# A change to a kernel

A Trainium2 kernel in raw Bass. Each change is traced through the code before it is run; then its result is given, and at the end why.

## The inputs

From the reference program:

~~~python
kernel_name = 'mk_flamingo_gated_d4_seqx_r8_d970b9'
~~~

The reference program's inputs, by name, type and shape:

~~~text
x: float32 [4, 256, 256]
ctx_512: float32 [4, 256, 64]
g_xattn: float32 [4]
g_ffn: float32 [4]
L0_xattn_Wq: float32 [64, 64]
L0_xattn_Wk: float32 [64, 64]
L0_xattn_gamma_raw: float32 []
L0_ffn_gate_w: float32 [16, 256]
L0_ffn_w13: float32 [16, 352, 256]
L0_ffn_w2: float32 [16, 256, 176]
L0_ffn_sw13: float32 [704, 256]
L0_ffn_sw2: float32 [256, 352]
L1_xattn_Wq: float32 [2048, 256]
L1_xattn_w_kc_q: float32 [16, 128, 192]
L1_xattn_w_kc_kv: float32 [16, 128, 64]
L1_xattn_W_qr: float32 [16, 192, 64]
L1_xattn_W_kr: float32 [16, 64, 64]
L1_xattn_Wo: float32 [256, 2048]
L1_ffn_w1: float32 [704, 256]
L1_ffn_w2: float32 [704, 256]
L1_ffn_w3: float32 [256, 704]
L2_xattn_Wc: float32 [256, 256]
L2_xattn_bc: float32 [256]
L2_ffn_W_base: float32 [256, 256]
L2_ffn_b_base: float32 [256]
L2_ffn_W_router: float32 [8, 256]
L2_ffn_A_w: float32 [8, 8, 256]
L2_ffn_B_w: float32 [8, 256, 8]
L3_xattn_Wq: float32 [256, 256]
L3_xattn_Wkv_expand: float32 [512, 64]
L3_xattn_Wout: float32 [256, 256]
L3_ffn_Wr: float32 [256, 8]
L3_ffn_br: float32 [8]
L3_ffn_Wd: float32 [8, 256, 16]
L3_ffn_bd: float32 [8, 16]
L3_ffn_Wu: float32 [8, 16, 256]
L3_ffn_bu: float32 [8, 256]
~~~

## The kernel

This version passes the check below. Parts that the changes do not touch are left out, as marked.

~~~python
from contextlib import ExitStack
import concourse.bass as bass
from concourse import mybir
F32 = mybir.dt.float32
BF16 = mybir.dt.bfloat16
ACT = mybir.ActivationFunctionType
ALU = mybir.AluOpType
AX = mybir.AxisListType.X
P = 128
NB = 4
S = 256
D = 256
TILES = NB * S // P
NH = 16
DC = 64
TOPK = int(S * 0.3)
E0, I0, K0 = 16, 176, 6
F0 = E0 * I0 + 2 * I0
CH0 = -(-F0 // P)
PAIRS0 = -(-CH0 // 2)
# ... lines 21 to 28 left out
ROUNDS = 2 * NB
PAIRS = NH // 2
ITEMS = ROUNDS * PAIRS
FOLD_AT = 3
ROUNDS_AT = {1: (0, 1), 2: (2, 3), 3: (4, 5), 4: (6,), 5: (7,), 6: (8,), 7: (9,)}
GRAPH_AT = 9
TURN_AT = 11
PHASES = ["moe", "latent", "ternary", "late"]
FILLS = {
    "moe": {0: 7, 1: 6, 2: 7, 3: 6, 4: 7, 5: 6, 6: 1},
# ... lines 39 to 44 left out
def normalised():
    order = []
    for b in range(NB):
        order += [("graph", b), ("moe", b)]
    order += [("latent", b) for b in range(NB)] + [("ternary", b) for b in range(NB)] + [("late", 0)]
    for n in range(ROUNDS + 1):
        if n + 1 < ROUNDS:
            order.append(("late", n + 1))
        if n:
            order.append(("job", n))
    return order
NORMALISED = normalised()
def after_moe(b):
    return NORMALISED.index(("moe", b + 1) if b + 1 < NB else ("latent", 0))
PAIRS1 = NH // 2
ITEMS1 = NB * PAIRS1
# ... lines 61 to 67 stand in the diff
        if n < ITEMS1:
            order.append((4, "t", n // PAIRS1, n % PAIRS1))
        if 1 <= n <= ITEMS1:
            order.append((6, "o", (n - 1) // PAIRS1, (n - 1) % PAIRS1))
        if n + 2 < ITEMS1:
            order.append((2 * (n % 2), "s", (n + 2) // PAIRS1, (n + 2) % PAIRS1))
        if n % PAIRS1 == TURN1_AT and n // PAIRS1 + 1 < NB:
            order.append((6, "turn", n // PAIRS1 + 1, 0))
        if n + Q_AHEAD < ITEMS1:
            order.append((6, "q", (n + Q_AHEAD) // PAIRS1, n % PAIRS1))
        if n >= 2 and (n - 2) % PAIRS1 == 0:
            order.append((7, "y", (n - 2) // PAIRS1, 0))
    return order
# ... lines 81 to 83 left out
def late_fills():
    order = [(0, "s", 0, 0), (2, "s", 0, 1)]
    for n in range(ITEMS + 1):
        r, p = n // PAIRS, n % PAIRS
        ahead = r + 1 < ROUNDS
        if n + 2 < ITEMS:
            order.append((2 * (n % 2), "s", (n + 2) // PAIRS, (n + 2) % PAIRS))
        if p == 0 and ahead:
            order.append((7, "turn", r + 1, 0))
        if p == 1 and r:
            order.append((7, "den", r - 1, 0))
        if p == 2 and ahead and causal(r + 1):
            order.append((7, "q", r + 1, 0))
        if p == 3 and ahead and causal(r + 1):
            order.append((7, "k", r + 1, 0))
        if p == 5 and r:
            order.append((7, "job_turn", r, 0))
        if p == 6 and r:
            order.append((7, "job_down", r, 0))
        if n < ITEMS:
            order += [(4, "t", r, p), (5, "tb", r, p)]
        if n and (n - 1) % 4 == 3:
            order.append((6, "o", (n - 1) // PAIRS, (n - 1) % PAIRS // 4))
        if p == 1 and r > 1:
            order.append((7, "job_mixed", r - 1, 0))
        if p == 2 and r:
            order.append((7, "y", r - 1, 0))
        if p == 3 and r > 1:
            order.append((7, "job_y", r - 1, 0))
        if p == 4 and ahead and causal(r + 1):
            order.append((7, "v", r + 1, 0))
        if p == 7:
            order.append((7, "den_turn", r, 0))
# ... lines 117 to 134 stand in the diff
            for bank, what, b, k in latent_fills() if phase == "latent" else late_fills():
                banks[bank].append((phase, what, b, k))
        else:
            for bank, n in FILLS[phase].items():
                banks[bank] += [(phase, b, k) for b in range(NB) for k in range(n)]
    return banks
BANK_FILLS = all_fills()
def fills_before(phase, bank):
    for n, key in enumerate(BANK_FILLS[bank]):
# ... lines 144 to 148 left out
def fill_at(phase, what, b, k=0):
    for bank, keys in BANK_FILLS.items():
        if (phase, what, b, k) in keys:
            return bank, keys.index((phase, what, b, k)) + 1
    raise KeyError((phase, what, b, k))
def build(nc, a, out):
    with ExitStack() as ctx:
# ... lines 156 to 159 left out
        PS = ctx.enter_context(nc.psum_tensor("PS", [P, 8, 512], F32))
# ... lines 161 to 169 left out
        ident = sb("ident", [P, P])
        identb = sb("identb", [P, P], BF16)
        ones = sb("ones", [P, P])
        gates = sb("gates", [P, 9])
        TG = sb("TG", [P, 9])
        CA = sb("CA", [P, 4])
        ctxT = sb("ctxT", [DC + 1, NB * S])
        W_g = sb("W_g", [P, 2, F0])
        W_u = sb("W_u", [P, 2, F0])
        W_d = sb("W_d", [P, CH0, D])
        W_r = sb("W_r", [P, 2, E0])
        sel_e = sb("sel_e", [P, F0], BF16)
# ... lines 182 to 196 left out
        NW = sb("NW", [P, 2, NH * DC])
        PM = sb("PM", [P, NH // 2, D])
        ropeN = sb("ropeN", [P, 2, 2, DC])
        VV = sb("VV", [P, TILES, 2 * DC])
# ... lines 201 to 217 left out
        FG = NH // 4
# ... lines 219 to 233 left out
        fold_b = sb("fold_b", [96, 4, 2, DC])
        fold_c = sb("fold_c", [P, 4, DC])
        wqk0 = sb("wqk0", [DC, 2, DC])
        qk0 = areas(W_d_flat, 0)(DC, 2, NB * S)
        mlp_w = sb("mlp_w", [P, 4 * H1 + CH1 * D])
        cut = areas(mlp_w, 0)
        sim = [cut(P, 2, S) for _ in range(NB)]
# ... lines 241 to 272 left out
        QM = [cut(P, 2, 2, S) for _ in range(2)]
# ... lines 274 to 285 left out
        ctxN = sb("ctxN", [P, TILES, DC])
        ctxNs = sb("ctxNs", [P, TILES, DC])
        r1, r2 = sb("r1", [P, 2 * DC]), sb("r2", [P, 2 * DC])
        filled = [sem(f"bank_filled{k}") for k in range(8)]
        drained = [sem(f"bank_drained{k}") for k in range(8)]
        consts_set = sem("consts_set")
        ident_ready = sem("ident_ready")
        context_loaded = sem("context_loaded")
        first_loaded = sem("first_loaded")
        fold_loaded = [sem(f"fold_loaded{n}") for n in range(2)]
        down_loaded = sem("down_loaded")
        router_loaded = sem("router_loaded")
        sel_loaded = sem("sel_loaded")
# ... lines 299 to 305 left out
        gates_ready = sem("gates_ready")
        qk_filled, qk_copied = sem("qk_filled"), sem("qk_copied")
        sim_filled, sim_scaled, sg_ready = sem("sim_filled"), sem("sim_scaled"), sem("sg_ready")
# ... lines 309 to 325 left out
        def next_no(phase, b):
            return NORMALISED.index((phase, 0)) + b + 1
        N_FIRST = 3
        @block.sync
        def _(sp):
            xv = a["x"].rearrange("(t p) d -> p t d", p=P)
            sp.dma_start(wqk0[:, :, :], a["wqk0"]).then_inc(context_loaded, 16)
            sp.dma_start(ctxT[0:DC, :], a["ctxT"]).then_inc(context_loaded, 16)
            sp.dma_start(ident[:, :], a["ident"]).then_inc(first_loaded, 16)
            sp.dma_start(gates[:, :], a["gates"]).then_inc(first_loaded, 16)
            sp.dma_start(X[:, :, :], xv).then_inc(first_loaded, 16)
            def fold_group(n):
# ... lines 338 to 364 stand in the diff
            sp.dma_start(w3[:, 0:full, :], a["w3T"][0:full * P, :].rearrange("(c p) d -> p c d", p=P)) \
                .then_inc(mlp_loaded, 16)
            sp.dma_start(w3[0:H1 - full * P, full, :], a["w3T"][full * P:H1, :]).then_inc(mlp_loaded, 16)
            sp.wait_ge(filled[6], fill("moe", 6, NB - 1, 0))
            for dst, name in ((half_rows, "half_rows"), (KG, "keys_2"), (VG, "values_2"), (wo_2, "wo_2"),
# ... lines 370 to 373 left out
                sp.dma_start(dst, a[name]).then_inc(late_loaded, 16)
            ov = out.rearrange("(t p) d -> p t d", p=P)
            for b in range(NB):
                bank, value = fill_at("late", "job_y", NB + 1 + b)
                sp.wait_ge(drained[bank], value)
                sp.dma_start(ov[:, 2 * b:2 * b + 2, :], X[:, 2 * b:2 * b + 2, :]).then_inc(stored, 16)
            sp.wait_ge(stored, 16 * NB)
        LATE = 16 * 19
        @block.gpsimd
        def _(pool):
# ... lines 384 to 396 left out
            for b in range(NB):
# ... lines 398 to 402 left out
                for e in range(2):
                    pool.tensor_tensor(VV[:, own, e * DC:(e + 1) * DC], halves[0], halves[1], ALU.add) \
# ... lines 405 to 408 left out
            def prepare(phase):
                def body(b, p, nb):
                    rstd(next_no(phase, b))
                return body
            for b in range(NB):
                rstd(next_no("latent", b))
            pool.wait_ge(filled[6], fill("moe", 6, NB - 1, 0))
# ... lines 416 to 418 left out
            for k, (w, c) in enumerate(((w12[:, 0:2, :], 0), (w12[:, 2:4, :], 1), (w3[:, 0:5, :], 2),
# ... lines 420 to 428 left out
                pool.tensor_tensor(wf, wf, less[0:parts, 0:n], ALU.subtract).then_inc(ternary_ready, 1)
                pool.wait_ge(ternary_ready, 3 * k + 3)
            pairs(pool, prepare("ternary"))
            for n in range(NORMALISED.index(("late", 1)), len(NORMALISED)):
# ... lines 433 to 451 stand in the diff
                    act.wait_ge(masked, b)
                act.activation(sg, sim[b], ACT.Tanh, scale=0.5).then_inc(sg_ready, 1)
            def evacuate(phase, what, b, k, *copies):
                bank, value = fill_at(phase, what, b, k)
                act.wait_ge(filled[bank], value)
                for dst, src in copies:
# ... lines 458 to 476 stand in the diff
                for i in range(2):
                    last = act.activation(EX[:, i, :], PS[:, 7, i * E0:(i + 1) * E0], ACT.Exp,
                                          bias=NMAX[:, i:i + 1], accum_out=Z[:, i:i + 1])
                last.then_inc(drained[7], 1)
                for c in range(PAIRS0):
                    g = c % 2
                    act.wait_ge(filled[g], fill("moe", g, b, c // 2))
                    if c >= 2:
                        act.wait_ge(drained[g], fill("moe", g, b, c // 2 - 1))
                    else:
                        act.wait_ge(drained[g], fill("moe", g, b, -1))
                    if c == PAIRS0 - 1:
                        act.activation(tanh_g[0:F0 % P, g, 0:S], PS[0:F0 % P, g, 0:S], ACT.Tanh, scale=0.5) \
                            .then_inc(tanh_ready, 1)
                    else:
                        act.activation(tanh_g[:, g, :], PS[:, g, :], ACT.Tanh, scale=0.5) \
                            .then_inc(tanh_ready, 1)
                    if c == 1:
                        evacuate("moe", "combine", b, 0, (CT[p][:, :], PS[:, 7, 0:P].bitcast(BF16)))
# ... lines 496 to 503 stand in the diff
                bank, _ = fill_at("latent", "kr", j)
                evacuate("latent", "kr", j, 0, (KR[:, 2 * j * S:(2 * j + 2) * S], PS[:, bank, :]))
            def query_out(m):
                b, i = m // PAIRS1, m % PAIRS1
                bank, _ = fill_at("latent", "q", b, i)
                evacuate("latent", "q", b, i, (qT1[:, m % (2 * PAIRS1), :], PS[:, bank, 0:S]))
            def latent_turned(b):
                bank, value = fill_at("latent", "turn", b)
                xt_out(value, (b + 1) % 2, bank)
            def exponents(n):
                act.wait_ge(row_max, n + 1)
                if n >= 2:
                    bank, value = fill_at("latent", "t", (n - 2) // PAIRS1, (n - 2) % PAIRS1)
# ... lines 517 to 525 left out
            def turned_out(n):
                if n >= 2:
                    bank, value = fill_at("latent", "o", (n - 2) // PAIRS1, (n - 2) % PAIRS1)
                    act.wait_ge(filled[bank], value)
                evacuate("latent", "t", n // PAIRS1, n % PAIRS1,
                         (PT[:, n % 2, :].rearrange("p (e s) -> p e s", e=2), PS[:, 4:6, :]))
            def outputs_out(n):
                evacuate("latent", "o", n // PAIRS1, n % PAIRS1, (OT1[:, n % 2, :], PS[:, 6, 0:S]))
# ... lines 534 to 555 left out
            def ternary(b, p, nb):
                for k in range(CH1):
# ... lines 558 to 563 left out
                    act.activation(tanh_g[0:m, k % 2, 0:S], PS[0:m, k % 3, 0:S], ACT.Tanh, scale=0.5) \
# ... lines 565 to 567 left out
            def masked_out(r, source):
                for e in range(2):
                    last = act.activation(QM[r % 2][:, e, :, :], source, ACT.Copy, scale=half_rows[:, e:e + 1])
                return last
            def late_queries(r):
                what = "q" if causal(r) else "turn"
# ... lines 574 to 658 left out
        def _(dve):
# ... lines 660 to 665 left out
            def start(at_):
                done[0], done[1] = at_, 0
# ... lines 668 to 681 left out
            def stats(b):
                link(dve.bn_stats(BN[:, 0, :], X[:, b * 2, :]))
                link(dve.bn_stats(BN[:, 1, :], X[:, b * 2 + 1, :]))
                part()
                dve.bn_aggr(MV[:, 0, :], BN[:, 0, :])
                dve.bn_aggr(MV[:, 1, :], BN[:, 1, :]).then_inc(mv_ready, 1)
            def normalise(n, b, used, bank=7):
                dve.wait_ge(rstd_ready, n + 1)
                if used is not None:
                    dve.wait_ge(filled[bank], used)
                for i in range(2):
                    last = dve.tensor_scalar(XN[:, i, :], X[:, b * 2 + i, :], MV[:, i, 0:1], RS[:, i:i + 1],
                                             ALU.subtract, ALU.mult)
                last.then_inc(xn_ready, 1)
# ... lines 696 to 701 left out
            for dst, value in ((neg_half[:, :], -0.5), (eps[:, :], 1e-5), (ones[:, :], 1.0),
                               (ctxT[DC:DC + 1, :], 1.0), (SC[:, :, :], LOW), (LG[:, :, :], LOW), (CM[:, :, :], 0.5),
                               (HW[:, :, :], 0.0), (WT[:, :], 0.0), (C3[:, :, :], 0.0)):
                last = dve.memset(dst, value)
            last.then_inc(consts_set, 1)
            rounds = (TOPK - 1) // 8
            def graph_round(b, r):
                if r == 0:
                    dve.wait_ge(sim_scaled, b + 1)
                cur = sim[b] if r == 0 else work
                for i in range(2):
                    last = dve.max(g8[:, i, :], cur[:, i, :])
                link(last)
                if r < rounds:
                    for i in range(2):
                        last = dve.match_replace(work[:, i, :], g8[:, i, :], cur[:, i, :], LOW)
                    link(last)
            def graph_mask(b):
# ... lines 720 to 722 left out
                for i in range(2):
                    last = dve.scalar_tensor_tensor(AM[:, i, :], sim[b][:, i, :], g8[:, i, kth:kth + 1],
                                                    sg[:, i, :], ALU.is_ge, ALU.mult)
                last.then_inc(masked, 1)
                dve.wait_ge(masked, b + 1)
            def graph_norm(b):
                n = NORMALISED.index(("graph", b))
                normalise(n, b, fill_at("moe", "turn", b - 2)[1] if b else None)
                dve.wait_ge(xn_ready, n + 1)
# ... lines 732 to 738 stand in the diff
                dve.wait_ge(drained[bank], value)
                xb = X[:, 2 * b:2 * b + 2, :]
# ... lines 741 to 748 stand in the diff
            link(dve.tensor_scalar(CA[:, 3:4], TG[:, 8:9], 0.125, 0.125, ALU.mult, ALU.add))
            link(dve.tensor_tensor(CA[:, 1:2], CA[:, 3:4], TG[:, 0:1], ALU.mult))
# ... lines 751 to 759 stand in the diff
            dve.wait_ge(consts_set, 1)
            def weight_sums():
                dve.wait_ge(mlp_loaded, 16 * 3)
                link(dve.memset(absum[:, :], 0.0))
                for k, w in enumerate((w12[:, 0:2, :], w12[:, 2:4, :], w3[:, 0:5, :])):
# ... lines 765 to 768 left out
            def thresholds():
                bank, value = fill_at("moe", "abs", 0)
                dve.wait_ge(filled[bank], value)
                dve.tensor_copy(mean_w[:, :], PS[:, bank, 0:4]).then_inc(drained[bank], 1)
                dve.wait_ge(drained[bank], value)
                link(dve.tensor_tensor(mean_w[:, 2:3], mean_w[:, 2:3], mean_w[:, 3:4], ALU.add))
# ... lines 775 to 780 stand in the diff
                dve.tensor_reduce(NMAX[:, :], PS[:, 7, 0:2 * E0].rearrange("p (a e) -> p a e", a=2), AX, ALU.max,
                                  negate=True).then_inc(nmax_ready, 1)
                dve.wait_ge(drained[bank], value)
                link(dve.reciprocal(RZ[:, :], Z[:, :]))
                for i in range(2):
# ... lines 786 to 807 left out
                for c in range(PAIRS0):
                    g, m, n = c % 2, P, 512
                    if c == PAIRS0 - 1:
                        m, n = F0 % P, S
                    dve.wait_ge(tanh_ready, b * PAIRS0 + c + 1)
                    dve.scalar_tensor_tensor(gated[0:m, 0:n], tanh_g[0:m, g, 0:n], 1.0, PS[0:m, g, 0:n],
                                             ALU.add, ALU.mult).then_inc(drained[g], 1)
                    dve.wait_ge(drained[g], fill("moe", g, b, c // 2))
                    dve.wait_ge(filled[2 + g], fill("moe", 2 + g, b, c // 2))
                    dve.tensor_tensor(hidden[0:m, 0:n], gated[0:m, 0:n], PS[0:m, 2 + g, 0:n], ALU.mult) \
                        .then_inc(drained[2 + g], 1)
                    dve.wait_ge(drained[2 + g], fill("moe", 2 + g, b, c // 2))
                    dve.wait_ge(filled[4 + g], fill("moe", 4 + g, b, c // 2))
                    if c >= 2:
                        dve.wait_ge(h_used, b * (PAIRS0 - 1) + c - 1)
                    dve.tensor_tensor(H[0:m, g, :, :].rearrange("p a s -> p (a s)")[:, 0:n], hidden[0:m, 0:n],
                                      PS[0:m, 4 + g, 0:n], ALU.mult).then_inc(drained[4 + g], 1)
                    if b + 1 < NB:
                        if c == 0:
                            stats(b + 1)
                        for r in ROUNDS_AT.get(c, ()):
                            graph_round(b + 1, r)
                        if c == 4:
                            graph_norm(b + 1)
# ... lines 832 to 837 left out
                            weight_sums()
                        if c == GRAPH_AT - 1:
                            thresholds()
                    if c == GRAPH_AT - 1:
                        stats((b + 1) % NB)
# ... lines 843 to 848 stand in the diff
                start(v_total[0])
            def sequence_end():
                v_total[0] = done[0] + done[1]
                start(v_total[0])
            def output(phase, b, gate):
# ... lines 854 to 860 left out
            def latent_maximum(n):
                bank = 2 * (n % 2)
                dve.wait_ge(filled[bank], fill_at("latent", "s", n // PAIRS1, n % PAIRS1)[1])
                dve.tensor_reduce(NM1[:, n % 2, :], PS[:, bank:bank + 2, :].rearrange("p e (i s) -> p (e i) s", i=2),
                                  AX, ALU.max, negate=True).then_inc(row_max, 1)
            def latent_scale(n):
                bank = 2 * (n % 2)
                dve.wait_ge(drained[bank], fill_at("latent", "s", n // PAIRS1, n % PAIRS1)[1])
                link(dve.reciprocal(DEN1[:, n % 2, :], DEN1[:, n % 2, :]))
# ... lines 870 to 883 stand in the diff
                b, p = n // PAIRS1, n % PAIRS1
                if n + 2 < ITEMS1:
                    latent_maximum(n + 2)
                    if p == TURN1_AT - 2 and b + 1 < NB:
                        stats((b + 2) % NB)
                    if p == TURN1_AT - 1 and b + 1 < NB:
                        latent_next(b + 1)
                    latent_scale(n + 2)
                if n >= PAIRS1 and p == 1:
                    output("latent", b - 1, TG[:, 1:2])
            sequence_end()
            def ternary(b, p, nb):
                dve.wait_ge(filled[6], fill("ternary", 6, b, -1))
                for k in range(CH1):
                    if k == 1:
                        stats(nb)
                    if k == 3:
                        normalise(next_no("ternary", b), nb, fill("ternary", 7, b, -1))
# ... lines 902 to 913 left out
            def late_norm(r):
                n = NORMALISED.index(("late", r))
                if r == 1:
                    used = fills_before("late", 7)
                else:
                    used = fill_at("late", "job_turn" if r > 2 else "turn", r - 2 if r > 2 else 1)[1]
                normalise(n, r % NB, used)
            def late_bias(r):
                dve.wait_ge(xn_ready, NORMALISED.index(("late", r)) + 1)
                add_bias(r, bc_2, TG[:, 2:3])
# ... lines 924 to 941 left out
            def inverses(r):
                bank, value = fill_at("late", "s", r, PAIRS - 1)
                dve.wait_ge(drained[bank], value)
                if r:
                    at_, turned = fill_at("late", "den_turn", r - 1)
                    dve.wait_ge(filled[at_], turned)
                dve.reciprocal(DENL[:, r % 2, :], DENL[:, r % 2, :]).then_inc(inverse_ready, 1)
            def divide(r):
                bank, value = fill_at("late", "den", r)
                dve.wait_ge(filled[bank], value)
                for c in range(2):
                    at_, turned = fill_at("late", "o", r, c)
                    dve.wait_ge(drained[at_], turned)
                dve.tensor_tensor(ON, OTR, PS[:, bank, :].rearrange("p (c s) -> p c s", c=2), ALU.mult) \
                    .then_inc(drained[bank], 1)
            def job_norm(r):
                n = NORMALISED.index(("job", r))
                what, at_ = ("turn", r + 1) if r + 1 < ROUNDS else ("job_turn", r - 1)
# ... lines 960 to 963 left out
            def job_down(r):
                kind, _ = job(r)
# ... lines 966 to 979 left out
            def job_choice(r):
                kind, _ = job(r)
# ... lines 982 to 1000 left out
            def job_weights(r):
                kind, _ = job(r)
# ... lines 1003 to 1020 left out
            def job_output(r):
# ... lines 1022 to 1025 left out
                dve.scalar_tensor_tensor(xb, PS[:, bank, :].rearrange("p (a d) -> p a d", a=2),
                                         TG[:, 6:7] if kind == "lora" else TG[:, 7:8], xb,
                                         ALU.mult, ALU.add).then_inc(drained[bank], 1)
                dve.wait_ge(drained[bank], value)
            def mixed(r):
                output("late", r, TG[:, 3:4] if causal(r) else TG[:, 2:3])
            sequence()
            late_maximum(0)
            stats(1)
            late_maximum(1)
            late_norm(1)
            add_bias(0, bc_2, TG[:, 2:3])
            late_bias(1)
            for n in range(ITEMS):
# ... lines 1040 to 1054 left out
                if p == 3 and r:
                    stats(job(r)[1])
                if p == 4 and r:
                    job_norm(r)
                if p == 5:
                    if r and job(r)[0] == "lora":
                        job_bias(r)
                    if r + 2 < ROUNDS:
                        stats((r + 2) % NB)
# ... lines 1064 to 1075 left out
            stats(NB - 1)
# ... lines 1077 to 1082 left out
        @block.tensor
        def _(pe):
            mm = pe.matmul
            pe.wait_ge(consts_set, 1)
            for k in range(8):
# ... lines 1088 to 1104 stand in the diff
                return bank
            def fold(n, k):
# ... lines 1107 to 1133 stand in the diff
                                            AM[:, i, m * P:(m + 1) * P], ident[:, :])
                last.then_inc(filled[bank], 1)
            def turn(n, drain):
                pe.wait_ge(xn_ready, n + 1)
                pe.wait_ge(drained[7], drain)
                for c in range(2):
                    for i in range(2):
                        last = pe.transpose(PS[:, 7, c * S + i * P:c * S + (i + 1) * P],
                                            XN[:, i, c * P:(c + 1) * P], ident[:, :])
# ... lines 1143 to 1153 stand in the diff
            for b in range(NB):
                p = b % 2
                begin("moe", "router", b)
                for i in range(2):
                    for c in range(2):
                        last = mm(PS[:, 7, i * E0:(i + 1) * E0], XT[p][:, c, i * P:(i + 1) * P], W_r[:, c, :],
                                  start=c == 0, stop=c == 1)
                last.then_inc(filled[7], 1)
                def chunks(c):
                    for f in range(2 * c, min(2 * c + 2, CH0)):
                        yield f, f % 2, f * P, min(P, F0 - f * P)
                def up(c):
                    for first, w in ((0, W_g), (2, W_u)):
                        k = first + c % 2
                        free("moe", k, b, c // 2)
                        for f, e, f0, m in chunks(c):
                            for d in range(2):
                                last = mm(PS[0:m, k, e * S:(e + 1) * S], w[:, d, f0:f0 + m], XT[p][:, d, :],
                                          start=d == 0, stop=d == 1)
                        last.then_inc(filled[k], 1)
                def weights(c):
                    k = 4 + c % 2
                    free("moe", k, b, c // 2)
                    if b == 0 and c == 0:
                        pe.wait_ge(sel_loaded, 16)
                    for f, e, f0, m in chunks(c):
                        last = mm(PS[0:m, k, e * S:(e + 1) * S], sel_e[:, f0:f0 + m], CT[p][:, :],
                                  start=True, stop=True)
                    last.then_inc(filled[k], 1)
                def down(c):
                    k = 4 + c % 2
                    pe.wait_ge(drained[k], fill("moe", k, b, c // 2))
                    if c == 0:
                        pe.wait_ge(down_loaded, 16 * 2)
                        free("moe", 6, b, 0)
                    for f, e, f0, m in chunks(c):
                        for i in range(2):
                            last = mm(PS[:, 6, i * D:(i + 1) * D], H[0:m, c % 2, e, i * P:(i + 1) * P],
                                      W_d[0:m, f, :], start=f == 0 and i == 0, stop=f == CH0 - 1,
                                      skip_group_check=True)
                    last.then_inc(h_used if c < PAIRS0 - 1 else filled[6], 1)
                for c in range(PAIRS0):
# ... lines 1196 to 1198 left out
                    if c == 1:
                        pe.wait_ge(comb_ready, b + 1)
                        begin("moe", "combine", b)
                        turned_w = PS[:, 7, 0:P].bitcast(BF16)
                        for i in range(2):
                            last = pe.transpose(turned_w[:, i * P:(i + 1) * P], C3[:, i, :], identb[:, :])
                        last.then_inc(filled[7], 1)
                        bank, value = fill_at("moe", "combine", b)
                        pe.wait_ge(drained[bank], value)
                    if c >= 1:
# ... lines 1209 to 1216 stand in the diff
                        pe.wait_ge(abs_ready, 1)
                        bank = begin("moe", "abs", 0)
                        mm(PS[:, bank, 0:4], ones[:, :], absum[:, :], start=True, stop=True) \
                            .then_inc(filled[bank], 1)
                    if c == TURN_AT:
                        turn(after_moe(b), fill_at("moe", "turn", b)[1] - 1)
                weights(PAIRS0 - 1)
                down(PAIRS0 - 2)
                down(PAIRS0 - 1)
            def latent_keys(j):
                if j == 0:
                    pe.wait_ge(kv_ready, 3 * NB)
                bank = begin("latent", "kr", j)
                for t in range(4):
                    last = pe.transpose(PS[:, bank, t * P:(t + 1) * P], VV[:, 4 * j + t, :], ident[:, :])
                last.then_inc(filled[bank], 1)
            def latent_turn(b):
                pe.wait_ge(xn_ready, next_no("latent", b) + 1)
                bank = begin("latent", "turn", b)
                for c in range(2):
                    for i in range(2):
                        last = pe.transpose(PS[:, bank, c * S + i * P:c * S + (i + 1) * P],
                                            XN[:, i, c * P:(c + 1) * P], ident[:, :])
                last.then_inc(filled[bank], 1)
            def latent_query(m):
                b, i = m // PAIRS1, m % PAIRS1
                if i == 0:
                    at_, turned = fill_at("latent", "turn", b - 1) if b else fill_at("moe", "turn", NB - 1)
                    pe.wait_ge(drained[at_], turned)
                bank = begin("latent", "q", b, i)
                for c in range(2):
                    last = mm(PS[:, bank, 0:S], NW[:, c, i * P:(i + 1) * P], XT[b % 2][:, c, :],
                              start=c == 0, stop=c == 1)
                last.then_inc(filled[bank], 1)
            def latent_scores(n):
                b, i = n // PAIRS1, n % PAIRS1
                if i == 0 and b % 2 == 0:
                    at_, keys = fill_at("latent", "kr", b // 2)
                    pe.wait_ge(drained[at_], keys)
                at_, query = fill_at("latent", "q", b, i)
                pe.wait_ge(drained[at_], query)
                bank = begin("latent", "s", b, i)
                for t in range(2):
                    for e in range(2):
                        rows = slice(e * DC, (e + 1) * DC)
                        last = mm(PS[:, bank + e, t * S:(t + 1) * S],
# ... lines 1263 to 1265 left out
            def latent_turned(n):
                pe.wait_ge(probs_scaled, n + 1)
                bank = begin("latent", "t", n // PAIRS1, n % PAIRS1)
                if n == 0:
                    at_, query = fill_at("latent", "q", 0, PAIRS1 - 1)
                    pe.wait_ge(drained[at_], query)
                for e in range(2):
                    for t in range(2):
                        for i in range(2):
                            col = (2 * e + i) * S + t * P
                            last = pe.transpose(PS[:, bank + e, t * S + i * P:t * S + (i + 1) * P],
                                                PR[:, n % 2, col:col + P], ident[:, :])
                last.then_inc(filled[bank], 1)
            def latent_values(n):
                b = n // PAIRS1
                at_, turned = fill_at("latent", "t", b, n % PAIRS1)
                pe.wait_ge(drained[at_], turned)
                bank = begin("latent", "o", b, n % PAIRS1)
                for t in range(2):
                    for e in range(2):
                        last = mm(PS[e * DC:(e + 1) * DC, bank, 0:S], VV[:, 2 * b + t, 0:DC],
# ... lines 1287 to 1289 left out
            def latent_output(n):
                b, i = n // PAIRS1, n % PAIRS1
                at_, values = fill_at("latent", "o", b, i)
                pe.wait_ge(drained[at_], values)
                bank, _ = fill_at("latent", "y", b)
# ... lines 1295 to 1301 left out
            for bank in (1, 3, 5):
                pe.wait_ge(drained[bank], fills_before("latent", bank))
# ... lines 1304 to 1357 left out
            def late_scores(n):
# ... lines 1359 to 1362 left out
                elif p == 0:
                    for what in ("q", "k") if causal(r) else ("turn",):
                        at_, value = fill_at("late", what, r)
                        pe.wait_ge(drained[at_], value)
# ... lines 1367 to 1381 left out
            def late_turned(n):
                r, p = n // PAIRS, n % PAIRS
                at_, value = fill_at("late", "s", r, p)
                pe.wait_ge(drained[at_], value)
# ... lines 1386 to 1397 left out
            def late_values(n):
                r, p = n // PAIRS, n % PAIRS
                c, e, tiles = heads_of(p)
                for half_ in ("t", "tb"):
                    at_, value = fill_at("late", half_, r, p)
                    pe.wait_ge(drained[at_], value)
                if p == 0 and causal(r):
                    at_, value = fill_at("late", "v", r)
                    pe.wait_ge(drained[at_], value)
                if p % 4 == 0:
                    begin("late", "o", r, c)
                for t in range(2):
                    q0 = P if causal(r) and t == 1 else 0
                    for x, j in enumerate(tiles):
# ... lines 1412 to 1414 left out
                        else:
                            at_ = h // 4 * 48 + 16 - 16 * e
# ... lines 1417 to 1424 left out
            def late_query(r):
                at_, value = fill_at("late", "turn", r)
                pe.wait_ge(drained[at_], value)
# ... lines 1428 to 1453 left out
            def denominators(r):
                at_, value = fill_at("late", "den_turn", r)
                pe.wait_ge(drained[at_], value)
# ... lines 1457 to 1460 left out
            def late_output(r):
                at_, value = fill_at("late", "den", r)
                pe.wait_ge(drained[at_], value)
# ... lines 1464 to 1472 left out
            def job_down(r):
                lora = job(r)[0] == "lora"
                at_, value = fill_at("late", "job_turn", r)
                pe.wait_ge(drained[at_], value)
# ... lines 1477 to 1484 left out
            def job_mixed(r):
                kind, _ = job(r)
# ... lines 1487 to 1493 left out
            def job_y(r):
                lora = job(r)[0] == "lora"
                at_, value = fill_at("late", "job_mixed", r)
                pe.wait_ge(drained[at_], value)
# ... lines 1498 to 1550 left out
def kernel(**inputs):
# ... lines 1552 to 1565 left out
    gates = np.concatenate([g["g_xattn"], g["g_ffn"], g["L0_xattn_gamma_raw"].reshape(1)])
# ... lines 1567 to 1581 left out
    arrays["wkq1T"] = groups(g["L1_xattn_w_kc_q"]).reshape(4, 4, P, 2, 96).transpose(0, 4, 3, 1, 2)
    arrays["wqr1T"] = groups(g["L1_xattn_W_qr"]).transpose(0, 3, 1, 2)
    arrays["wkr1T"] = groups(g["L1_xattn_W_kr"]).transpose(0, 3, 1, 2)
    arrays["wkv1"] = groups(g["L1_xattn_w_kc_kv"]).transpose(0, 2, 1, 3)
# ... lines 1586 to 1606 left out
    scale = np.zeros((P, 2), f32)
# ... lines 1608 to 1642 left out
~~~

## The check

Each version is built for the chip and then run in the instruction-level simulator with its race detector on. The run must end, and the outputs must be finite and agree with the reference within bounds. A version can fail by a data race, a semaphore race, a deadlock, NaN or inf, wrong values, a read of memory that it has not written, or a refusal by the build. The simulator fills memory that was never written with NaN and refuses most reads of bytes that still belong to an earlier tile.

## Change 1, to the kernel above

~~~diff
--- before.py
+++ after.py
@@ -61,7 +61,7 @@
 Q_AHEAD = PAIRS1
 TURN1_AT = 4
 def latent_fills():
-    order = [(6, "kr", 0, 0), (4, "q", 0, 0), (5, "q", 0, 1), (0, "s", 0, 0), (4, "q", 0, 2), (5, "q", 0, 3),
+    order = [(7, "kr", 0, 0), (4, "q", 0, 0), (5, "q", 0, 1), (0, "s", 0, 0), (4, "q", 0, 2), (5, "q", 0, 3),
              (2, "s", 0, 1), (7, "turn", 0, 0), (6, "kr", 1, 0)]
     order += [(4 + i % 2, "q", 0, i) for i in range(4, PAIRS1)]
     for n in range(ITEMS1 + 2):
@@ -117,18 +117,27 @@
     order += [(7, "den", ROUNDS - 1, 0), (7, "job_mixed", ROUNDS - 1, 0), (7, "job_y", ROUNDS - 1, 0), (7, "y", ROUNDS - 1, 0)]
     order += [(7, "job_" + step, ROUNDS, 0) for step in ("turn", "down", "mixed", "y")]
     return order
+START_FOLDS = [(0, 0), (0, 1), (0, 2), (0, 3), (1, 0), (1, 3), (1, 1), (1, 2), (2, 0), (2, 3)]
+LATER_FOLDS = [(2, 1), (2, 2), (3, 0), (3, 3), (3, 1), (3, 2)]
+def fold_phase(n, k):
+    return "begin" if (n, k) in START_FOLDS else "moe"
+def graph_phase(b):
+    return "moe" if b else "begin"
 def moe_fills():
-    order = [("fold", 0, k) for k in range(3)] + [("graph", 0, 0), ("fold", 0, 3), ("turn", -1, 0)]
+    order = [("turn", -1, 0)]
     for b in range(NB):
         order += [("router", b, 0), ("combine", b, 0)]
         if b + 1 < NB:
-            order += [("fold", b + 1, k) for k in range(4)] + [("graph", b + 1, 0)]
+            order += [("fold", n, k) for n, k in (LATER_FOLDS if b == 0 else ())] + [("graph", b + 1, 0)]
         else:
             order.append(("abs", 0, 0))
         order.append(("turn", b, 0))
     return [("moe",) + key for key in order]
 def all_fills():
     banks = {k: ["start"] for k in range(8)}
+    for m, (n, k) in enumerate(START_FOLDS):
+        banks[7 - m % 2].append(("begin", "fold", n, k))
+    banks[5].append(("begin", "graph", 0, 0))
     banks[7] += moe_fills()
     for phase in PHASES:
         if phase in ("latent", "late"):
@@ -338,27 +347,31 @@
                 for dst, name in zip(fold_w[n % 2], ("wq1", "wkq1T", "wqr1T", "wkr1T", "wkv1", "wo1T")):
                     sp.dma_start(dst, a[name][n]).then_inc(fold_loaded[n % 2], 16)
             fold_group(0)
+            fold_group(1)
             sp.dma_start(W_r[:, :, :], a["w_r0"]).then_inc(router_loaded, 16)
-            for k in range(3):
+            def expert_slice(k):
                 cols = slice(k * SLICE0, (k + 1) * SLICE0 if k < 2 else F0)
                 sp.dma_start(W_g[:, :, cols], a["w_g0"][:, :, cols]).then_inc(expert_loaded[k], 16)
                 sp.dma_start(W_u[:, :, cols], a["w_u0"][:, :, cols]).then_inc(expert_loaded[k], 16)
-                if k == 0:
-                    sp.dma_start(sel_e[:, :], a["sel_e"]).then_inc(sel_loaded, 16)
-                    sp.wait_ge(sim_filled, NB)
-                    full = F0 // P
-                    sp.dma_start(W_d[:, 0:full, :], a["w_d0"][0:full * P, :].rearrange("(c p) d -> p c d", p=P)) \
-                        .then_inc(down_loaded, 16)
-                    sp.dma_start(W_d[0:F0 - full * P, full, :], a["w_d0"][full * P:F0, :]) \
-                        .then_inc(down_loaded, 16)
-            fold_group(1)
+            expert_slice(0)
+            bank, value = fill_at("begin", "fold", 0, 3)
+            sp.wait_ge(filled[bank], value)
+            fold_group(2)
+            sp.dma_start(sel_e[:, :], a["sel_e"]).then_inc(sel_loaded, 16)
+            sp.wait_ge(sim_filled, NB)
+            full = F0 // P
+            sp.dma_start(W_d[:, 0:full, :], a["w_d0"][0:full * P, :].rearrange("(c p) d -> p c d", p=P)) \
+                .then_inc(down_loaded, 16)
+            sp.dma_start(W_d[0:F0 - full * P, full, :], a["w_d0"][full * P:F0, :]).then_inc(down_loaded, 16)
+            expert_slice(1)
+            bank, value = fill_at("begin", "fold", 1, 2)
+            sp.wait_ge(filled[bank], value)
+            fold_group(3)
+            expert_slice(2)
             sp.dma_start(ctxN[:, :, :], a["ctx"].rearrange("(t p) d -> p t d", p=P)).then_inc(rope_loaded, 16)
             sp.dma_start(ctxNs[:, :, :], a["ctx_swapped"].rearrange("(t p) d -> p t d", p=P)) \
                 .then_inc(rope_loaded, 16)
             sp.dma_start(ropeN[:, :, :, :], a["ropeN"]).then_inc(rope_loaded, 16)
-            for n in range(2, FG):
-                sp.wait_ge(filled[7], fill_at("moe", "fold", n - 2, 3)[1])
-                fold_group(n)
             sp.wait_ge(graph_added, NB)
             sp.dma_start(w12[:, :, :], a["w12"]).then_inc(mlp_loaded, 16)
             full = H1 // P
@@ -433,19 +446,15 @@
                 rstd(n)
         @block.scalar
         def _(act):
-            for n in range(2):
-                for k in range(2):
-                    act.wait_ge(qk_filled, 2 * n + k + 1)
-                    act.activation(qk0[:, k, n * 512:(n + 1) * 512], PS[0:DC, 4 + 2 * k + n, :], ACT.Copy) \
-                        .then_inc(qk_copied, 1)
-                for b in (2 * n, 2 * n + 1):
-                    act.wait_ge(sim_filled, b + 1)
-                    act.activation(sim[b], PS[:, b, :].rearrange("p (a b) -> p a b", a=2), ACT.Copy, scale=0.0625) \
-                        .then_inc(sim_scaled, 1)
-            act.wait_ge(first_loaded, 16 * N_FIRST)
-            act.activation(TG[:, 0:8], gates[:, 0:8], ACT.Tanh)
-            act.activation(TG[:, 8:9], gates[:, 8:9], ACT.Tanh, scale=0.5).then_inc(gates_ready, 1)
-            act.activation(identb[:, :], ident[:, :], ACT.Copy).then_inc(ident_ready, 1)
+            def projected_out(b):
+                act.wait_ge(qk_filled, b + 1)
+                act.activation(qk0[:, :, b * S:(b + 1) * S],
+                               PS[0:DC, 4 + b % 2, :].rearrange("p (k s) -> p k s", k=2), ACT.Copy) \
+                    .then_inc(qk_copied, 1)
+            def similarity_out(b):
+                act.wait_ge(sim_filled, b + 1)
+                act.activation(sim[b], PS[:, b, :].rearrange("p (a b) -> p a b", a=2), ACT.Copy, scale=0.0625) \
+                    .then_inc(sim_scaled, 1)
             def edge_gates(b):
                 act.wait_ge(sim_scaled, b + 1)
                 if b:
@@ -458,19 +467,33 @@
                     last = act.activation(dst, src, ACT.Copy)
                 last.then_inc(drained[bank], 1)
             def fold_out(n, k):
-                dst, src = [(fold_b[:, :, :, :], PS[0:96, 7, :].rearrange("p (h c d) -> p h c d", h=4, c=2)),
-                            (fold_c[:, :, :], PS[:, 7, 0:4 * DC].rearrange("p (h d) -> p h d", h=4)),
-                            (NW[:, :, 4 * n * DC:(4 * n + 4) * DC], PS[:, 7, :].rearrange("p (c n) -> p c n", c=2)),
-                            (PM[:, 2 * n:2 * n + 2, :], PS[:, 7, :].rearrange("p (h d) -> p h d", h=2))][k]
-                evacuate("moe", "fold", n, k, (dst, src))
+                bank, _ = fill_at(fold_phase(n, k), "fold", n, k)
+                dst, src = [(fold_b[:, :, :, :], PS[0:96, bank, :].rearrange("p (h c d) -> p h c d", h=4, c=2)),
+                            (fold_c[:, :, :], PS[:, bank, 0:4 * DC].rearrange("p (h d) -> p h d", h=4)),
+                            (NW[:, :, 4 * n * DC:(4 * n + 4) * DC],
+                             PS[:, bank, :].rearrange("p (c n) -> p c n", c=2)),
+                            (PM[:, 2 * n:2 * n + 2, :], PS[:, bank, :].rearrange("p (h d) -> p h d", h=2))][k]
+                evacuate(fold_phase(n, k), "fold", n, k, (dst, src))
+            projected_out(0)
+            similarity_out(0)
+            act.wait_ge(first_loaded, 16 * N_FIRST)
+            act.activation(TG[:, 0:8], gates[:, 0:8], ACT.Tanh)
+            act.activation(TG[:, 8:9], gates[:, 8:9], ACT.Tanh, scale=0.5).then_inc(gates_ready, 1)
+            for b in range(1, NB):
+                projected_out(b)
+                fold_out(0, b - 1)
+                similarity_out(b)
+            act.activation(identb[:, :], ident[:, :], ACT.Copy).then_inc(ident_ready, 1)
+            fold_out(0, 3)
             edge_gates(0)
-            for k in range(4):
-                fold_out(0, k)
+            for n, k in START_FOLDS[4:9]:
+                fold_out(n, k)
             def xt_out(value, p, bank=7):
                 act.wait_ge(filled[bank], value)
                 act.activation(XT[p][:, :, :], PS[:, bank, :].rearrange("p (c s) -> p c s", c=2), ACT.Copy) \
                     .then_inc(drained[bank], 1)
             xt_out(fill_at("moe", "turn", -1)[1], 0)
+            fold_out(*START_FOLDS[9])
             for b in range(NB):
                 p = b % 2
                 act.wait_ge(nmax_ready, b + 1)
@@ -496,8 +519,8 @@
                     if b + 1 < NB:
                         if c == 2:
                             edge_gates(b + 1)
-                        if FOLD_AT <= c < FOLD_AT + 4:
-                            fold_out(b + 1, c - FOLD_AT)
+                        if b == 0 and 0 <= c - FOLD_AT < len(LATER_FOLDS):
+                            fold_out(*LATER_FOLDS[c - FOLD_AT])
                     if c == TURN_AT:
                         xt_out(fill_at("moe", "turn", b)[1], 1 - p)
             def keys_out(j):
@@ -732,7 +755,7 @@
                 xb = X[:, 2 * b:2 * b + 2, :]
                 link(dve.scalar_tensor_tensor(xb, XN[:, :, :], CA[:, 0:1], xb, ALU.mult, ALU.add))
             def graph_add(b):
-                bank, value = fill_at("moe", "graph", b)
+                bank, value = fill_at(graph_phase(b), "graph", b)
                 dve.wait_ge(filled[bank], value)
                 dve.tensor_tensor(S2, AM, PS[:, bank, :].rearrange("p (a s) -> p a s", a=2), ALU.add) \
                     .then_inc(drained[bank], 1)
@@ -741,8 +764,7 @@
                 dve.scalar_tensor_tensor(xb, S2, CA[:, 1:2], xb, ALU.mult, ALU.add).then_inc(graph_added, 1)
                 dve.wait_ge(graph_added, b + 1)
             start(0)
-            for r in range(rounds):
-                graph_round(0, r)
+            graph_round(0, 0)
             dve.wait_ge(gates_ready, 1)
             link(dve.tensor_scalar(CA[:, 2:3], TG[:, 8:9], -0.5, 0.5, ALU.mult, ALU.add))
             link(dve.tensor_tensor(CA[:, 0:1], CA[:, 2:3], TG[:, 0:1], ALU.mult))
@@ -751,9 +773,12 @@
             link(dve.tensor_scalar(CA[:, 2:3], TG[:, 5:6], 0.5, None, ALU.mult))
             dve.wait_ge(first_loaded, 16 * N_FIRST)
             stats(0)
-            graph_round(0, rounds)
+            graph_round(0, 1)
+            graph_round(0, 2)
+            graph_norm(0)
+            for r in range(3, rounds + 1):
+                graph_round(0, r)
             graph_mask(0)
-            graph_norm(0)
             graph_add(0)
             stats(0)
             normalise(1, 0, None)
@@ -775,6 +800,9 @@
                 link(dve.tensor_scalar(mean_w[:, 0:3], mean_w[:, 0:3], 1.0 / (H1 * D), 1e-8, ALU.mult, ALU.add))
                 dve.tensor_scalar(thr[:, 0, :], mean_w[:, 0:3], 0.5, None, ALU.mult)
                 dve.tensor_scalar(thr[:, 1, :], mean_w[:, 0:3], -0.5, None, ALU.mult).then_inc(thr_ready, 1)
+            def latent_next(b):
+                bank, used = fill_at("latent", "turn", b - 1) if b else fill_at("moe", "turn", NB - 1)
+                normalise(next_no("latent", b), (b + 1) % NB, used, bank)
             for b in range(NB):
                 bank, value = fill_at("moe", "router", b)
                 dve.wait_ge(filled[bank], value)
@@ -843,6 +871,10 @@
                     if c == GRAPH_AT:
                         normalise(after_moe(b), (b + 1) % NB,
                                   fill_at("moe", "turn", b - 1)[1])
+                    if b == NB - 1 and c == TURN_AT:
+                        stats(1)
+                    if b == NB - 1 and c == PAIRS0 - 1:
+                        latent_next(0)
                 add_residual("moe", b, TG[:, 4:5])
             v_total[0] = done[0] + done[1]
             def sequence():
@@ -870,14 +902,9 @@
                 rows = PR[:, n % 2, :].rearrange("p (k s) -> p k s", k=4)
                 dve.tensor_tensor(rows, rows, DEN1[:, n % 2, :].unsqueeze(2).to_broadcast([P, 4, S]), ALU.mult) \
                     .then_inc(probs_scaled, 1)
-            def latent_next(b):
-                bank, used = fill_at("latent", "turn", b - 1) if b else fill_at("moe", "turn", NB - 1)
-                normalise(next_no("latent", b), (b + 1) % NB, used, bank)
             sequence()
             latent_maximum(0)
-            stats(1)
             latent_maximum(1)
-            latent_next(0)
             latent_scale(0)
             latent_scale(1)
             for n in range(ITEMS1 + 2):
@@ -1088,17 +1115,17 @@
                 pe.sem_inc(filled[k], 1)
                 pe.sem_inc(drained[k], 1)
             pe.wait_ge(context_loaded, 16 * 2)
-            for n in range(2):
+            def projected(b):
                 for k in range(2):
-                    mm(PS[0:DC, 4 + 2 * k + n, :], wqk0[:, k, :], ctxT[0:DC, n * 512:(n + 1) * 512],
-                       start=True, stop=True).then_inc(qk_filled, 1)
-                pe.wait_ge(qk_copied, 2 * n + 2)
-                for b in (2 * n, 2 * n + 1):
-                    for i in range(2):
-                        last = mm(PS[:, b, i * S:(i + 1) * S], qk0[:, 0, (2 * b + i) * P:(2 * b + i + 1) * P],
-                                  qk0[:, 1, b * S:(b + 1) * S], start=True, stop=True)
-                    last.then_inc(sim_filled, 1)
-            pe.wait_ge(first_loaded, 16 * N_FIRST)
+                    last = mm(PS[0:DC, 4 + b % 2, k * S:(k + 1) * S], wqk0[:, k, :], ctxT[0:DC, b * S:(b + 1) * S],
+                              start=True, stop=True)
+                last.then_inc(qk_filled, 1)
+            def similarity(b):
+                pe.wait_ge(qk_copied, b + 1)
+                for i in range(2):
+                    last = mm(PS[:, b, i * S:(i + 1) * S], qk0[:, 0, (2 * b + i) * P:(2 * b + i + 1) * P],
+                              qk0[:, 1, b * S:(b + 1) * S], start=True, stop=True)
+                last.then_inc(sim_filled, 1)
             def begin(phase, what, b, k=0):
                 bank, value = fill_at(phase, what, b, k)
                 pe.wait_ge(drained[bank], value - 1)
@@ -1107,27 +1134,27 @@
                 wq1, wkq1T, wqr1T, wkr1T, wkv1, wo1T = fold_w[n % 2]
                 if k == 0:
                     pe.wait_ge(fold_loaded[n % 2], 16 * 6 * (n // 2 + 1))
-                begin("moe", "fold", n, k)
+                bank = begin(fold_phase(n, k), "fold", n, k)
                 for h in range(4):
                     if k == 3:
                         q = DC * (h % 2)
-                        last = mm(PS[q:q + DC, 7, (h // 2) * S:(h // 2 + 1) * S], wkv1[:, h, :],
+                        last = mm(PS[q:q + DC, bank, (h // 2) * S:(h // 2 + 1) * S], wkv1[:, h, :],
                                   wo1T[:, h, :], start=True, stop=True)
                         continue
                     for c in range(2):
                         if k == 0:
-                            last = mm(PS[0:96, 7, (h * 2 + c) * DC:(h * 2 + c + 1) * DC],
+                            last = mm(PS[0:96, bank, (h * 2 + c) * DC:(h * 2 + c + 1) * DC],
                                       wqr1T[:, h, c * 96:(c + 1) * 96], wkr1T[:, h, :], start=True, stop=True)
                         elif k == 1:
-                            last = mm(PS[:, 7, h * DC:(h + 1) * DC], wkq1T[:, c, h, :], fold_b[:, h, c, :],
+                            last = mm(PS[:, bank, h * DC:(h + 1) * DC], wkq1T[:, c, h, :], fold_b[:, h, c, :],
                                       start=c == 0, stop=c == 1)
                         else:
-                            last = mm(PS[:, 7, c * S + h * DC:c * S + (h + 1) * DC],
+                            last = mm(PS[:, bank, c * S + h * DC:c * S + (h + 1) * DC],
                                       wq1[:, h, c * P:(c + 1) * P], fold_c[:, h, :], start=True, stop=True)
-                last.then_inc(filled[7], 1)
+                last.then_inc(filled[bank], 1)
             def graph_turn(b):
                 pe.wait_ge(masked, b + 1)
-                bank = begin("moe", "graph", b)
+                bank = begin(graph_phase(b), "graph", b)
                 for m in range(2):
                     for i in range(2):
                         last = pe.transpose(PS[:, bank, m * S + i * P:m * S + (i + 1) * P],
@@ -1143,11 +1170,21 @@
                 last.then_inc(filled[7], 1)
             def free(phase, k, b, n):
                 pe.wait_ge(drained[k], fill(phase, k, b, n - 1))
-            for k in range(3):
-                fold(0, k)
+            projected(0)
+            similarity(0)
+            for b in range(1, NB):
+                projected(b)
+                fold(0, b - 1)
+                similarity(b)
+            fold(0, 3)
+            pe.wait_ge(first_loaded, 16 * N_FIRST)
+            for n, k in START_FOLDS[4:7]:
+                fold(n, k)
             graph_turn(0)
-            fold(0, 3)
+            for n, k in START_FOLDS[7:9]:
+                fold(n, k)
             turn(1, fill_at("moe", "turn", -1)[1] - 1)
+            fold(*START_FOLDS[9])
             pe.wait_ge(sim_scaled, NB)
             pe.wait_ge(router_loaded, 16)
             pe.wait_ge(ident_ready, 1)
@@ -1209,8 +1246,8 @@
                         weights(c - 1)
                     if c >= 2:
                         down(c - 2)
-                    if b + 1 < NB and FOLD_AT <= c < FOLD_AT + 4:
-                        fold(b + 1, c - FOLD_AT)
+                    if b == 0 and 0 <= c - FOLD_AT < len(LATER_FOLDS):
+                        fold(*LATER_FOLDS[c - FOLD_AT])
                     if c == GRAPH_AT and b + 1 < NB:
                         graph_turn(b + 1)
                     elif c == GRAPH_AT:
~~~

### Trace

1. Hunks in order.
 - `latent_fills`: the first key fill moves from bank 6 to bank 7.
 - Tables: `START_FOLDS` (ten folds) goes to banks 7 and 6 alternately under phase "begin", graph 0 to bank 5, and `LATER_FOLDS` (six) stays on bank 7 under "moe".
 - Sync queue: `fold_group(1)` is loaded early, groups 2 and 3 behind waits on `filled`.
 - Scalar: projection and similarity copies go per batch, with fold copies interleaved.
 - Scalar: `fold_out` reads the bank from `fill_at`.
 - Scalar and tensor: the moe loop runs six folds at b == 0 only.
 - Vector: `graph_add` uses `graph_phase`, `graph_norm(0)` moves earlier, and `stats(1)` and `latent_next(0)` move into the last moe batch.
 - Tensor: `projected`, `similarity`, `fold` and the start sequence are rewritten, using banks 4 to 7, `qk_filled`, `qk_copied`, `filled` and `drained`.

2. Bank tables by hand. `banks[7 - m % 2]` gives bank 7: start, (0,0), (0,2), (1,0), (1,1), (2,0), then `("turn", -1)`, fill values 1 to 7. Bank 6 gets start, (0,1), (0,3), (1,3), (1,2), (2,3), values 1 to 6. Bank 5 gets start, then graph 0 with value 2. The tensor engine's order inside each bank matches: (0,0), (0,2), (1,0), (1,1), (2,0), turn, and (0,1), (0,3), (1,3), (1,2), (2,3). The counts agree.

3. Is the shared use of banks 4 and 5 by `projected` ordered? Batch 0 writes bank 4, batch 1 bank 5, batch 2 bank 4, batch 3 bank 5. `projected(2)` follows `similarity(0)`, which held `pe.wait_ge(qk_copied, b + 1)` at 1, so bank 4 had been copied. `projected(3)` follows `similarity(1)`, at 2. `graph_turn(0)` in bank 5 comes after `similarity(3)`, at 4. All of these hand-overs are closed by `qk_copied`. Rows 0 to 63, two 256-column halves, fill one 2 KiB bank. The copy of `[DC, 2, S]` into `qk0[:, :, b * S:(b + 1) * S]` agrees in shape, and `similarity(b)` reads only columns of batch b.

4. Now the fold's internal chain. `fold_out(n, 0)` writes `fold_b`, `fold(n, 1)` reads `fold_b[:, h, c, :]`, `fold_out(n, 1)` writes `fold_c`, and `fold(n, 2)` reads `fold_c[:, h, :]`. Formerly every fold sat on bank 7, so `begin`'s `pe.wait_ge(drained[bank], value - 1)` for fold k also waited for the copy of fold k-1. That one wait served two purposes: the bank being free and the operand being written. With two banks, does it still serve the second?

5. First trip, (0,1). Its bank is 6 and its value is 2, so `begin` waits for `drained[6] >= 1`. The tensor engine itself supplies that 1 with `pe.sem_inc(drained[k], 1)`. The copy that writes `fold_b` raises `drained[7]` from 1 to 2, which this wait does not look at. Within `fold`, the only other wait is `fold_loaded`, and only for k == 0.

6. Could an earlier wait on the tensor queue order it? The queue runs `projected(1)`, `fold(0, 0)`, `similarity(1)`, `projected(2)`, `fold(0, 1)`. `similarity(1)` waits for `qk_copied >= 2`, which is raised by `projected_out(1)`. On the scalar queue the order is `projected_out(b)`, `fold_out(0, b - 1)`, `similarity_out(b)`, so for b = 1 that increment comes before `fold_out(0, 0)`. `projected(2)` waits on nothing. Thus no wait seen by the tensor engine covers `fold_out(0, 0)` before the read of `fold_b`.
 The architecture page of the Trainium skill says each engine has its own instruction stream and synchronizes only through semaphores, so program text order gives nothing here. The write and read of `fold_b` are unordered.

7. Middle trip, (0,2). Its bank is 7 and its value 3: it waits for `drained[7] >= 2`, the copy of (0,0). The copy of (0,1), which writes `fold_c`, raises `drained[6]` to 2. `similarity(2)` waits for `qk_copied >= 3`, raised by `projected_out(2)`, which stands before `fold_out(0, 1)` on the scalar queue. A second unordered pair, on `fold_c`.

8. Later start folds. (1,1) is on bank 7 behind (1,0), waiting for `drained[7] >= 4`, so `fold_b` is ordered there. (1,2) is on bank 6 with value 5: it waits for `drained[6] >= 4`, the copy of (1,3), while `fold_c` comes from (1,1), whose copy raises `drained[7]` to 5. Between them `graph_turn(0)` waits for `masked >= 1`, which depends on `edge_gates(0)`, placed before the group 1 copies on the scalar queue. So (1,2) is also open. Group 2's (2,1) and all of group 3 run on bank 7 alone. (2,1) follows `fold_out(2, 0)` through bank 7's later drains, (2,2) follows (2,1), and group 3's order 0, 3, 1, 2 on one bank orders every operand.

9. What does a run on the likely timing read? After `fold(0, 0)` the tensor engine has four matmuls of 256 columns before `fold(0, 1)`, while the scalar copy is about 512 columns. The copy may finish before the read, or not, since the scalar queue may also be held at `first_loaded`. If late, `fold_b` holds NaN fill. In either case no semaphore separates the two accesses, which is what a race detector looks for.

10. Sync queue. `fold_group(2)` overwrites buffers 0 after `filled` of (0,3), which is last of group 0 on the tensor queue. `fold_group(3)` waits for (1,2), last of group 1. `fold` with n = 2 waits for 16 * 6 * 2 on `fold_loaded[0]`. `W_d` overlays `qk0`, and its load still waits for `sim_filled >= NB`, after all similarity reads. These close, and no cycle appears: each waited fold depends only on earlier loads.

11. Turn and moe. `turn(1, 7 - 1)` needs `drained[7] >= 6`, the copy of (2,0), which precedes `xt_out` on the scalar queue. `free("moe", 6, b, 0)` should need the bank 6 start folds drained; the remaining lines of `fill` are left out. Banks 0 to 3 are reused after `pe.wait_ge(sim_scaled, NB)`. No hang is found.

12. Vector moves. `graph_norm(0)` needs `rstd_ready` 1 after `stats(0)`, still earlier in that queue. F0 = 3168, CH0 = 25 and PAIRS0 = 13, so `stats(1)` at c = 11 follows the normalise at c = 9, the last reader of the older `MV`. `latent_next(0)` at c = 12 waits for the moe turn of batch 3 before overwriting `XN`. Batch 1's `X` was finished two batches earlier. Key fill 0 on bank 7 goes through `begin` and `keys_out`'s `fill_at`. All are consistent.

13. Weighing. The unordered `fold_b` pair is present on every schedule and is met first; the `fold_c` pairs of (0,2) and (1,2) follow. An early read is possible only on some timings, and would be a consequence of the same missing order. The forecast is a data race on `fold_b` between the scalar copy of fold (0,0) and the matmuls of fold (0,1).

Verdict before the run: it fails with a data race (chance of passing: 4 in 100).

### Result

The version failed with a data race.

~~~text
RaceCondition: Single-core race (core 0)
WRITE(fold_b) without proper synchronization with prior op READ(fold_b) which is PE instruction #19, but this WRITE is only synchronized with PE instructions through #14.
Prior Instruction I-4087 :  PE Matmult wait:S[bank_drained6]>=1 out=[dt.float32@PS_set+3072:[[4096, 128], [1, 64]]] in=[dt.float32@fold_b_set:[[512, 96], [1, 64]], dt.float32@arena_set+1024:[[8992, 96], [1, 128]]] start_tensor_calc=True stop_tensor_calc=False tile_size=(128, 128) tile_position=(0, 0) 
Current Instruction I-358 : ACT Activation wait:S[bank_filled7]>=2 out=[dt.float32@fold_b_set:[[512, 96], [1, 512]]] in=[dt.float32@PS_set+3584:[[4096, 96], [1, 512]], 0, 1, 0] func=ActivationFunctionType.Copy  update:S[bank_drained7]++1
~~~

## Trying a fix

Steps 5 and 6 found this. PE instruction #19 belongs to fold (0,1), whose wait `bank_drained6>=1` is the initial count; I-358 is the copy of (0,0), raising `bank_drained7`. Steps 7 and 8 name the `fold_c` twins. Waiting inside `fold` for the previous stage's own drain covers all.

~~~diff
--- before.py
+++ after.py
@@ -1135,4 +1135,7 @@
                 if k == 0:
                     pe.wait_ge(fold_loaded[n % 2], 16 * 6 * (n // 2 + 1))
+                if k in (1, 2):
+                    at_, copied = fill_at(fold_phase(n, k - 1), "fold", n, k - 1)
+                    pe.wait_ge(drained[at_], copied)
                 bank = begin(fold_phase(n, k), "fold", n, k)
                 for h in range(4):
~~~

Fold (0,1) now waits for `drained[7]` at 2, (0,2) for `drained[6]` at 2 and (1,2) for `drained[7]` at 5. Each copy stands on the scalar queue before anything that needs the waiting fold, so no cycle appears, and no count changes. Overwrites of `fold_b` and `fold_c` follow a later fold's `filled`. The remaining risk is a hidden fault in the early loads, whose overlays are left out, or the moved vector steps. Chance of passing: 77 in 100.

The patched version passed the check.

The pass confirms the missing order and shows no deadlock; the patched version was not run on a chip. The patch cures the fault. It gives up the overlap of a fold's matmuls with the copy that makes their operand, which was never safe. For folds whose previous stage is on the same bank, such as (1,1) and the group 3 ones, `begin` already covers that copy and the new wait adds no order.

## Why change 1 failed

The rule comes from the code, and the architecture page agrees that engines synchronize only through semaphores: a matmul that reads an operand copied out by the scalar engine needs a wait that covers that copy. `begin` waits only for its own fold's bank. In the passing kernel every fold used bank 7, so that wait also covered the previous copy. A chip is exposed too: the matmul can read `fold_b` before its copy lands.

The trace in hindsight. Steps 4 to 6 decided it. The trace describes a read that may come too early; the message names the same pair as a write after that read, because the detector recorded the read first.

Step 1 is inexact in "using banks 4 to 7": `similarity(b)` writes `PS[:, b, ...]`, which is banks 0 to 3. Nothing in the forecast rests on it.

Step 9 is false in "the scalar queue may also be held at `first_loaded`". That wait stands before `projected_out(1)`, whose increment makes `qk_copied` 2, and `similarity(1)` needs it before `fold(0, 1)`. It cannot make the copy late relative to the read.

The `fold_c` pairs of steps 7 and 8, (0,2) and (1,2), recount correctly; the failing run does not show them, and the patched version's wait closes both. Step 11's `free` on bank 6 rested on left-out lines; the patched version's pass shows no fault there.

To carry over. When work that shared one PSUM bank is spread over two, check whether the wait for the bank to be drained was also the only wait for an SBUF operand copied out of the previous fill.
